# A change to a kernel

A Trainium2 kernel in raw Bass. Each change is traced through the code before it is run; then its result is given, and at the end why.

## The inputs

From the reference program:

~~~python
kernel_name = 'mk_seq_preln_d1_jaxref_r4_13ca23'
~~~

The reference program's inputs, by name, type and shape:

~~~text
L0_attn_x: float32 [8, 512, 256]
L0_attn_wq: float32 [256, 256]
L0_attn_wk: float32 [256, 256]
L0_attn_wv: float32 [256, 256]
L0_attn_wo: float32 [256, 256]
L0_attn_wg1: float32 [256, 128]
L0_attn_wg2: float32 [128, 256]
L0_attn_norm_w: float32 [256]
L0_ffn_centroids: float32 [8, 256]
L0_ffn_ln_g: float32 [8, 256]
L0_ffn_ln_b: float32 [8, 256]
L0_ffn_w1: float32 [8, 1024, 256]
L0_ffn_b1: float32 [8, 1024]
L0_ffn_w2: float32 [8, 256, 1024]
L0_ffn_b2: float32 [8, 256]
~~~

## The kernel

This version passes the check below. Parts that the changes do not touch are left out, as marked.

~~~python
from contextlib import ExitStack
from collections import namedtuple
import numpy as np
import concourse.bass as bass
from concourse import mybir
ALU = mybir.AluOpType
ACT = mybir.ActivationFunctionType
F32 = mybir.dt.float32
BF16 = mybir.dt.bfloat16
F32R = mybir.dt.float32r
I32 = mybir.dt.int32
U8 = mybir.dt.uint8
AX_X = mybir.AxisListType.X
P = 128
# ... lines 15 to 19 left out
def number(s):
    return s.half * s.of + s.par
def need(eng, sem, per, s, k):
    base = per * s.par + k + 1
    if not isinstance(s.half, int):
        eng.wait_ge(sem, s.half * (s.of * per) + base)
    elif s.of * per * s.half + base > 1:
        eng.wait_ge(sem, s.of * per * s.half + base)
# ... lines 28 to 30 left out
def build_program(nc, x, wq, wk, wv, wo, wg1, wg2, norm_w, centroids_t, ln_g, ln_b, w1_t, b1, w2_t, b2, out):
    NSEQ, T, D = x.shape
    G1 = wg1.shape[1]
    E = b2.shape[0]
    F = w1_t.shape[1] // (E * (D // P))
    TJ = T // P
    DC = D // P
    H = D // P
    NCH = H * TJ
    FC = F // P
# ... lines 41 to 45 left out
    MASKED = 5
# ... lines 47 to 51 left out
    EARLY = NSEQ - 3
    SLOTS = 4
    NA = 3 * SLOTS
    PAIRS = NCH // 2
    LAST = (TILES - 1) // SLOTS
    assert EARLY * T > E * (P - 1) + (NA - 1) * P
# ... lines 58 to 60 left out
    with ctx:
        def sb(name, shape, dt):
            return ctx.enter_context(nc.sbuf_tensor(name, shape, dt))
        def sem(name):
            return ctx.enter_context(nc.semaphore(name))
        w2_sb = sb("w2_sb", [P, E * FC * D], F32)
# ... lines 67 to 73 left out
            def take(self, n):
                self.at += n
                assert self.at <= self.end, (self.at, self.end)
                return arena[:, self.at - n:self.at]
# ... lines 78 to 81 left out
        x_sb = [lay.take(TJ * D) for _ in range(2)]
# ... lines 83 to 87 left out
        kq, decay, v_sb, gate, attn_t = ([None, None] for _ in range(5))
# ... lines 89 to 107 left out
        x_res = lay.take(TJ * D)
# ... lines 109 to 114 left out
        lay3 = Layout(0, dead_at)
        w1_now = [lay3.take(DC * F) for _ in range(SLOTS)]
        gathered = [lay3.take(RW + 2)[:, 0:RW] for _ in range(SLOTS)]
        h_sb = lay3.take(F)
        h_act = lay3.take(F)
# ... lines 120 to 130 left out
        rest_e = lay2.take(E)
        small = lay2.take(10 * E)
        ntile_i = lay2.take(2 * E).bitcast(I32)
        ge_f = lay2.take(TS * E)
        by_ge = lay2.take(TS * E)
# ... lines 136 to 148 stand in the diff
        b_col = sb("b_col", [P, E * DC], F32)
        b1_col = sb("b1_col", [P, E * FC], F32)
        aff = sb("aff", [P, TJ * E], F32)
        iota_e = sb("iota_e", [P, E], F32)
        iota_t = sb("iota_t", [P, TS], F32)
        iota_p = sb("iota_p", [P, 1], F32)
        minus_half = sb("minus_half", [P, 2 * TJ], F32)
        tile_expert = sb("tile_expert", [P, TS], I32)
# ... lines 157 to 167 left out
        bank_a = [ctx.enter_context(nc.psum_tensor(f"bank_a{i}", [P, 512], F32)) for i in range(2)]
# ... lines 169 to 172 left out
        s_xres = sem("xres_loaded")
        s_row_out = [sem(f"rows_stored{i}") for i in range(2)]
# ... lines 175 to 177 left out
        s_small = sem("small_loaded")
        s_w1 = [sem(f"w1_loaded{i}") for i in range(SLOTS)]
        s_w2 = sem("w2_loaded")
        s_b2 = sem("b2_loaded")
# ... lines 182 to 214 left out
        s_at0 = sem("attn_diag_set")
# ... lines 216 to 218 left out
        s_pick = sem("level_picked")
# ... lines 220 to 223 left out
        s_state = sem("state_ready")
        s_o = sem("o_done")
        s_og = sem("o_gated")
# ... lines 227 to 230 left out
        s_x1 = sem("x1_ready")
# ... lines 232 to 244 left out
        s_r = sem("tile_table_step")
        s_idx = sem("indices_ready")
        s_put = sem("put_ready")
        s_rows = [sem(f"rows_gathered{i}") for i in range(SLOTS)]
        s_zt = sem("z_transposed")
        s_xl = sem("xl_ready")
        s_h = sem("h_done")
        s_hb = sem("h_biased")
        s_hr = sem("h_ready")
# ... lines 254 to 256 left out
        s_out = [sem(f"rows_out{i}") for i in range(SLOTS)]
        s_mask = sem("mask_made")
        def tiles(buf, w=D):
            return buf.rearrange("p (j d) -> p j d", d=w)
# ... lines 261 to 271 left out
        def keys(buf, h=None):
            n = PAIRS if h is None else PAIRS // H
            return strided(buf, 0 if h is None else h * n * PAIR, [PAIR, n], [K_ODD - K_EVEN, 2], [1, P])
# ... lines 275 to 297 left out
        x_t = x.rearrange("b (j p) d -> b p j d", p=P)
        def seq_rows(ap, s):
            if isinstance(s.half, int):
                return ap[number(s)]
            return ap[bass.ds(number(s), 1)].squeeze(0)
        def need_apart(eng, sem, per, s, k):
            need(eng, sem, per, s, k)
            eng.sem_inc(s_held, 1)
        def column(buf, t):
            if isinstance(t.half, int):
                return buf[:, number(t):number(t) + 1]
            return buf[:, bass.ds(number(t), 1)]
# ... lines 310 to 313 left out
        def expert_of(t):
            if isinstance(t.half, int):
                return tile_expert[0:1, number(t):number(t) + 1]
            return tile_expert[0:1, bass.ds(number(t), 1)]
# ... lines 318 to 325 left out
        LAST_BUT_ONE, LAST_SEQ = Step(NSEQ // 2 - 1, 0, 2), Step(NSEQ // 2 - 1, 1, 2)
        def tile(n):
            return Step(n // SLOTS, n % SLOTS, SLOTS)
        def rounds(eng, turn):
            with eng.Fori(NA // SLOTS, LAST - 1) as r:
                for i in range(SLOTS):
                    turn(Step(r, i, SLOTS))
            for i in range((LAST - 1) * SLOTS, TILES):
                turn(Step(i // SLOTS, i % SLOTS, SLOTS))
        def exists(t):
            return not isinstance(t.half, int) or number(t) < TILES
        @block.sync
        def _(sp):
            sp.dma_start(tiles(x_sb[0]), x_t[0]).then_inc(s_x[0], 16)
            sp.dma_start(wk_sb.rearrange("p (c n) -> p c n", c=DC), wk.rearrange("(c p) n -> p c n", p=P)).then_inc(s_wqk, 16)
            sp.dma_start(wq_sb.rearrange("p (c n) -> p c n", c=DC), wq.rearrange("(c p) n -> p c n", p=P)).then_inc(s_wqk, 16)
            sp.dma_start(tiles(x_sb[1]), x_t[1]).then_inc(s_x[1], 16)
            sp.dma_start(wo_sb.rearrange("p (c n) -> p c n", c=DC), wo.rearrange("(c p) n -> p c n", p=P)).then_inc(s_wo_in, 16)
            sp.dma_start(norm_col[:, :], norm_w).then_inc(s_wo_in, 16)
            sp.dma_start(cent_sb[:, :], centroids_t).then_inc(s_small, 16)
            sp.dma_start(g_col[:, :], ln_g).then_inc(s_small, 16)
            sp.dma_start(b_col[:, :], ln_b).then_inc(s_small, 16)
            sp.dma_start(b1_col[:, :], b1).then_inc(s_small, 16)
            for e in range(E):
                w = slice(e * FC * D, (e + 1) * FC * D)
                sp.dma_start(w2_sb[:, w], w2_t[:, w]).then_inc(s_w2, 16)
            def step(a, b, c, nxt):
                ahead = before(nxt, -1) if nxt is not None else None
# ... lines 354 to 362 stand in the diff
                    need(sp, s_state, 5, c, 5)
                    need(sp, s_dz, H, b, H)
# ... lines 365 to 370 stand in the diff
                    sp.wait_ge(s_idx, 1 if number(t) < NA else 3)
                e = sp.value_load(expert_of(t), min_val=0, max_val=E - 1)
# ... lines 373 to 381 stand in the diff
            start_at_one(pool, [*s_ve.values(), *s_neg.values(), *s_rstd.values(), *s_shift.values(), s_sloti, s_tree, s_qk, s_q0, s_bscale])
            made = 0
            def own(ins):
                nonlocal made
# ... lines 386 to 400 left out
            pool.memset(skip[:, 0:NA], 0)
# ... lines 402 to 423 left out
            def norm(n, s):
                need_apart(pool, s_mom[n], TJ, s, TJ)
                pool.tensor_scalar(neg_mean[n][:, :], mom[n][:, :, 0], -1.0, None, ALU.mult).then_inc(s_neg[n], 1)
                pool.tensor_scalar(var_eps[n][:, :], mom[n][:, :, 1], EPS, None, ALU.add).then_inc(s_ve[n], 1)
# ... lines 428 to 432 left out
            def double_norm(s):
                need_apart(pool, s_mom["u"], TJ, s, TJ)
                pool.tensor_scalar(neg_mean["u"][:, :], mom["u"][:, :, 0], -1.0, None, ALU.mult).then_inc(s_neg["u"], 1)
                pool.tensor_scalar(var_eps["u"][:, 0:TJ], mom["u"][:, :, 1], EPS, None, ALU.add).then_inc(s_ve["u"], 1)
                pool.tensor_scalar(var_eps["u"][:, TJ:2 * TJ], mom["u"][:, :, 1], 1.0 + EPS, EPS * EPS, ALU.mult,
                                   ALU.add).then_inc(s_ve["u"], 1)
# ... lines 439 to 442 left out
                pool.tensor_tensor(shift["u"][:, :].rearrange("p (two j) -> p two j", two=2),
                                   neg_mean["u"][:, :].unsqueeze(1).broadcast_to([P, 2, TJ]),
                                   rstd["u"][:, :].rearrange("p (two j) -> p two j", two=2), ALU.mult).then_inc(s_shift["u"], 1)
                pool.tensor_scalar(base_scale[:, :], rstd["u"][:, 0:TJ], 1.0, None, ALU.add).then_inc(s_bscale, 1)
            def scatter_rows(c):
                n = number(c)
                need(pool, s_slot, 2, c, 2)
                pool.tensor_copy(slot_i[:, n * TJ:(n + 1) * TJ], slot_f[:, n * TJ:(n + 1) * TJ]).then_inc(s_sloti, 1)
                need_apart(pool, s_sloti, 1, c, 1)
                need_apart(pool, s_zn, TJ, c, TJ)
                need_apart(pool, s_base, TJ, c, TJ)
                need_apart(pool, s_alpha, 1, c, 1)
                for j in range(TJ):
                    t = n * TJ + j
# ... lines 457 to 473 stand in the diff
                    need(pool, s_f0, H, a, H)
                    need(pool, s_state, 5, before(a, 2), 5)
                    for l in range(1, LEVELS + 1):
                        if l > 1:
# ... lines 478 to 484 left out
                if c is not None:
# ... lines 486 to 489 left out
                if a is None:
                    need(pool, s_on, TJ, b, 0)
                    norm("o", b)
                if nxt is not None:
                    need(pool, s_xn, TJ, nxt, 0)
                    norm("x", nxt)
                if a is not None:
                    need(pool, s_o, 2, before(a, 2), 2)
                    pool.tensor_tensor(queries(kq[a.par]), q_raw.rearrange("p (m s) -> p m s", s=2 * P),
                                       tree(dec, 0).rearrange("p (m s) -> p m s", s=2 * P), ALU.mult).then_inc(s_q0, 1)
            def gather(n):
                p = n % SLOTS
                need(pool, s_yo, 1, Step(n // SLOTS - 1, p, SLOTS), 1)
                pool.indirect_dma_start(out=gathered[p].bitcast(I32), out_offset=None, in_=rows,
                                        in_offset=bass.IndirectOffsetOnAxis(ap=take_idx[:, n:n + 1], axis=0)).then_inc(s_rows[p], 16)
            def target(n):
                p = n % SLOTS
                pool.wait_ge(s_rows[p], 16 * (n // SLOTS) + 16)
                pool.tensor_scalar(put_of[:, n:n + 1], gathered[p][:, 2 * D + 1:2 * D + 2], skip[:, n:n + 1], None, ALU.add).then_inc(s_put, 1)
            def scatter(n):
                p = n % SLOTS
                pool.wait_ge(s_put, n + 1)
                need(pool, s_yo, 1, Step(n // SLOTS, p, SLOTS), 1)
                pool.indirect_dma_start(out=out, out_offset=bass.IndirectOffsetOnAxis(ap=put_of[:, n:n + 1], axis=0),
                                        in_=y_out[p], in_offset=None, bounds_check=N - 1, oob_is_err=False).then_inc(s_out[p], 16)
            def turn(n):
                target(n)
                if n + SLOTS < TILES:
                    pool.wait_ge(s_put, n + 1)
                    gather(n + SLOTS)
                scatter(n)
            norm("x", Step(0, 0, 2))
# ... lines 522 to 532 stand in the diff
            for n in range(NA - SLOTS, TILES):
                turn(n)
            for p in range(SLOTS):
                pool.wait_ge(s_out[p], 16 * ((TILES - p + SLOTS - 1) // SLOTS))
        @block.scalar
        def _(act):
            start_at_one(act, [s_wide, s_mix, s_xn, s_f, s_on, s_xnt, s_k, s_qs, s_g1, s_v, s_gate, s_kt, s_ont, s_x1t, s_alpha, s_zn, s_base, s_xl, s_hr])
# ... lines 540 to 552 left out
            def wide_pick(b, l):
                h = 2 ** l
                need(act, s_lev, H * LEVELS, b, H * l + H)
                if l == MASKED:
                    need(act, s_at0, H, b, H)
# ... lines 558 to 562 left out
            def normed(n, dst, src, s, j, done):
                act.activation(dst, tiles(src)[:, j], ACT.Identity, bias=shift[n][:, j:j + 1],
                               scale=rstd[n][:, j:j + 1]).then_inc(done, 1)
            def x_norm(a):
                need(act, s_shift["x"], 1, a, 1)
                need(act, s_tp, DC, a, 0)
                for j in range(TJ):
                    normed("x", tiles(xn)[:, j], x_sb[a.par], a, j, s_xn)
            def xn_copy(a, i):
# ... lines 572 to 574 left out
                copy(xn_t[:, i * T:(i + 1) * T], bank_a[i][:, :]).then_inc(s_xnt, 1)
            def k_sigmoid(a, h):
# ... lines 577 to 579 left out
                act.activation(keys(kq[a.par], h), split_chunks(bank_a[h][:, :]), ACT.Sigmoid).then_inc(s_k, 1)
# ... lines 581 to 586 left out
            def q_sigmoid(a, h):
# ... lines 588 to 591 left out
                act.activation(q_raw[:, h * T:(h + 1) * T], bank_a[h][:, :], ACT.Sigmoid).then_inc(s_qs, 1)
            def o_norm(c, j):
                need(act, s_shift["o"], 1, c, 1)
                normed("o", tiles(o_sb)[:, j], o_sb, c, j, s_on)
# ... lines 596 to 600 left out
            def g1_copy(a):
                need(act, s_g1z, 1, a, 1)
                copy(g1_t, bank_a[0][:, :]).then_inc(s_g1, 1)
# ... lines 604 to 613 left out
            def v_copy(a, i):
                if i == 0:
                    need(act, s_o, 2, before(a, 2), 2)
                need(act, s_vz, 2, a, i + 1)
                copy(v_sb[a.par][:, i * 512:(i + 1) * 512], bank_a[1 - i][:, :]).then_inc(s_v, 1)
            def gate_sigmoid(a, i):
                if i == 0:
                    need(act, s_og, 2, before(a, 2), 2)
                need(act, s_gz, 2, a, i + 1)
                act.activation(gate[a.par][:, i * 512:(i + 1) * 512], bank_a[1 - i][:, :], ACT.Sigmoid).then_inc(s_gate, 1)
            def alphas(c):
                need(act, s_best, 1, c, 1)
                act.activation(tiles(row_sb, RW)[:, :, 2 * D], aff_best[:, :], ACT.Sigmoid)
                n = number(c)
                copy(tiles(row_sb, RW)[:, :, 2 * D + 1], ids[:, n * TJ:(n + 1) * TJ]).then_inc(s_alpha, 1)
            def rows_of(c):
                need(act, s_shift["u"], 1, c, 1)
                need(act, s_bscale, 1, c, 1)
                n = number(c)
                if n > 0:
                    act.wait_ge(s_row_out[n > EARLY], 16 * TJ * (n - EARLY if n > EARLY else n))
                for j in range(TJ):
                    act.activation(tiles(row_sb, RW)[:, j, 0:D], tiles(x1)[:, j], ACT.Identity,
                                   bias=shift["u"][:, TJ + j:TJ + j + 1],
                                   scale=rstd["u"][:, TJ + j:TJ + j + 1]).then_inc(s_zn, 1)
                    act.activation(tiles(row_sb, RW)[:, j, D:2 * D], tiles(x1)[:, j], ACT.Identity,
                                   bias=shift["u"][:, j:j + 1], scale=base_scale[:, j:j + 1]).then_inc(s_base, 1)
            def step(a, b, c, nxt):
                def of(s, f, *args):
                    if s is not None:
# ... lines 644 to 651 left out
                if b is not None:
# ... lines 653 to 655 left out
                if b is not None:
# ... lines 657 to 659 left out
                of(a, k_sigmoid, 1)
                of(a, one_minus_k, 0)
                of(b, mix, 4, 0)
                of(a, q_sigmoid, 0)
                of(c, o_copy, 0)
# ... lines 665 to 670 stand in the diff
                of(b, wide_pick, 5)
                of(a, q_sigmoid, 1)
                of(b, wide_pick, 6)
                of(b, k_tok_copies)
                of(a, g1_copy)
                of(a, v_copy, 0)
                of(a, v_copy, 1)
# ... lines 678 to 683 stand in the diff
                of(c, rows_of)
                of(c, alphas)
            def gains(t):
                if isinstance(t.half, int):
                    act.wait_ge(s_idx, 1 if number(t) < NA else 3)
                e = act.value_load(expert_of(t), min_val=0, max_val=E - 1)
                need(act, s_zt, 1, t, 1)
                need(act, s_h, 2, before(t, 2), 2)
                for i in range(DC):
                    act.activation(xl_t[t.par % 2][:, i * P:(i + 1) * P], bank_b[0][:, i * P:(i + 1) * P], ACT.Identity,
                                   bias=b_col[:, bass.ds(e * DC + i, 1)], scale=g_col[:, bass.ds(e * DC + i, 1)]).then_inc(s_xl, 1)
            def relu(t):
                need(act, s_ye, 1, t, 0)
                for i in range(2):
                    need(act, s_hb, 2, t, i + 1)
                    w = slice(i * F // 2, (i + 1) * F // 2)
                    act.activation(h_act[:, w], h_sb[:, w], ACT.Relu).then_inc(s_hr, 1)
            def turn(t):
                relu(t)
                if exists(before(t, -2)):
# ... lines 704 to 727 stand in the diff
        def _(pe):
            start_at_one(pe, [s_tp, s_kz, s_qz, s_g1z, s_vz, s_gz, s_dz, s_lev, s_k7, s_kv, s_o, s_ot, s_y, s_t2, s_affz, s_rank, s_zt, s_h, s_ye])
            def level(b, l, h):
                buf = kq[b.par]
                if l == 0:
                    need(pe, s_q0, 1, b, 1)
                need(pe, s_mix, 2 * H * LEVELS, b, 2 * (H * l + h + 1))
                if l <= MASKED + 1:
                    need(pe, s_pick, 2 * MASKED, b, 2 * max(l - 1, 0))
# ... lines 737 to 740 left out
            def transposes(a, i):
                need(pe, s_xn, TJ, a, TJ)
                need(pe, s_at0, H, a, 0)
                for j in range(TJ):
                    m = pe.transpose(bank_a[i][:, j * P:(j + 1) * P], tiles(xn)[:, j, i * P:(i + 1) * P], ident[:, :])
# ... lines 746 to 749 left out
            def k_proj(a, h, i):
                need(pe, s_xnt, DC, a, max(h, i) + 1)
                m = channels(wk_sb, D, h, bank_a[h], i)
                if i == DC - 1:
                    m.then_inc(s_kz, 1)
            def q_proj(a, h, i):
                need(pe, s_k, H, a, h + 1)
                m = channels(wq_sb, D, h, bank_a[h], i)
                if i == DC - 1:
                    m.then_inc(s_qz, 1)
            def g1_proj(a, i):
                need(pe, s_q, H, a, 1)
                m = channels(wg1_sb, G1, 0, bank_a[0], i)
                if i == DC - 1:
                    m.then_inc(s_g1z, 1)
            def v_proj(a, half):
# ... lines 766 to 769 left out
                for j in range(2):
                    for i in range(DC):
                        t0 = i * T + (2 * half + j) * P
                        m = pe.matmul(bank_a[1 - half][:, j * D:(j + 1) * D], xn_t[:, t0:t0 + P], wv_sb[:, i * D:(i + 1) * D],
                                      start=(i == 0), stop=(i == DC - 1))
                m.then_inc(s_vz, 1)
            def gate_proj(a, half):
                need(pe, s_g1, 1, a, 1)
                need(pe, s_v, 2, a, half + 1)
                for j in range(2):
                    t0 = (2 * half + j) * P
                    m = pe.matmul(bank_a[1 - half][:, j * D:(j + 1) * D], g1_t[:, t0:t0 + P], wg2_sb[:, :], start=True, stop=True)
                m.then_inc(s_gz, 1)
            def diagonal(a, h):
                need(pe, s_qk, 1, a, 1)
                need(pe, s_gate, 2, a, h + 1)
                pe.matmul(bank_a[1 - h][:, :], ones[:, :], qk[:, h * T:(h + 1) * T], start=True, stop=True).then_inc(s_dz, 1)
            def k_transposes(b):
                need(pe, s_up, 2 * H * LEVELS, b, 2 * H * LEVELS)
                need(pe, s_og, 2, b, 0)
# ... lines 790 to 807 left out
            def outputs(b, half, between=None):
                need(pe, s_pick, 2 * MASKED, b, 2 * MASKED)
                need(pe, s_wide, 6, b, 6)
                need(pe, s_state, 5, b, 5)
                for c in (2 * half, 2 * half + 1):
                    for h in range(H):
# ... lines 814 to 820 left out
                        if (c % 2, h) == (1, H - 1):
                            m.then_inc(s_o, 1)
                        if between is not None:
                            between(2 * (c * H + h))
                            between(2 * (c * H + h) + 1)
            def o_transposes(c, i):
                if i == 0:
                    need(pe, s_aff, 1, c, 0)
                else:
                    need(pe, s_x1t, DC, c, 0)
                    need(pe, s_slot, 2, c, 0)
                for j in range(TJ):
                    need(pe, s_on, TJ, c, TJ if i else j + 1)
                    m = pe.transpose(bank_c[i][:, j * P:(j + 1) * P], tiles(o_sb)[:, j, i * P:(i + 1) * P], ident[:, :])
                m.then_inc(s_ot, 1)
# ... lines 836 to 843 left out
            def x1_transposes(c):
                need(pe, s_x1, 2, c, 2)
                for i in range(DC):
                    for j in range(TJ):
                        m = pe.transpose(bank_c[i][:, j * P:(j + 1) * P], tiles(x1)[:, j, i * P:(i + 1) * P], ident[:, :])
# ... lines 849 to 857 left out
            def ranks(c):
                need(pe, s_route, 6, c, 6)
                need(pe, s_x1t, DC, c, DC)
                if number(c) in (EARLY - 1, NSEQ - 1):
                    pe.matmul(bank_c[1][:, E * TJ:E * (TJ + 1)], ones[:, :], upto5[:, :, TJ], start=True, stop=True).then_inc(s_total, 1)
                pe.matmul(bank_c[1][:, 0:E * TJ], earlier, hot5[:, :, 1:TJ + 1], start=True, stop=False)
                pe.matmul(bank_c[1][:, 0:E * TJ], ones[:, :], upto5[:, :, 0:TJ], start=False, stop=True).then_inc(s_rank, 1)
            def step(a, b, c, nxt):
                def of(s, f, *args):
                    if s is not None:
                        f(s, *args)
                if b is not None and isinstance(b.half, int) and number(b) == 0:
                    pe.wait_ge(s_wo, DC)
                    pe.wait_ge(s_small, 64)
# ... lines 872 to 874 left out
                if c is not None and isinstance(c.half, int) and number(c) == 0:
# ... lines 876 to 880 left out
                if c is not None and number(c) > 0:
                    ranks(before(c, 1))
                of(a, k_proj, 0, 0)
                of(b, level, 1, 0)
# ... lines 885 to 890 stand in the diff
                of(a, q_proj, 0, 0)
                of(b, level, 3, 0)
                of(a, q_proj, 0, 1)
# ... lines 894 to 899 stand in the diff
                of(c, out_proj, 0, 0)
                of(b, level, 5, 0)
                of(c, out_proj, 0, 1)
                of(b, level, 5, 1)
                of(c, out_proj, 1, 0)
                of(b, level, 6, 0)
# ... lines 906 to 911 stand in the diff
                of(b, k_transposes)
                of(a, g1_proj, 1)
                of(b, key_values)
                of(a, v_proj, 0)
                of(a, v_proj, 1)
                of(a, gate_proj, 0)
                if a is None:
# ... lines 919 to 925 left out
                if b is not None:
                    outputs(b, 0, None if c is None else lambda n: affinity(c, n))
                of(a, diagonal, 1)
                of(b, outputs, 1)
            def z_transposes(t):
                p = t.par
                pe.wait_ge(s_rows[p], t.half * 16 + 16)
                need(pe, s_xl, DC, t, 0)
# ... lines 934 to 943 stand in the diff
                        m = pe.matmul(bank_a[k // 4][:, k % 4 * P:(k % 4 + 1) * P], w1_now[t.par][:, i * F + k * P:i * F + (k + 1) * P],
                                      xl_t[t.par % 2][:, i * P:(i + 1) * P], start=(i == 0), stop=(i == DC - 1))
                    if k % 4 == 3:
                        m.then_inc(s_h, 1)
            def down(t):
                p = t.par % 2
                if isinstance(t.half, int):
                    pe.wait_ge(s_idx, 1 if number(t) < NA else 3)
                e = pe.value_load(expert_of(t), min_val=0, max_val=E - 1)
                need(pe, s_yb, 1, before(t, 2), 1)
                for k in range(FC):
                    if k % 4 == 0:
                        need(pe, s_hr, 2, t, k // 4 + 1)
                    m = pe.matmul(bank_l[p][:, 0:D], h_act[:, k * P:(k + 1) * P], w2_sb[:, bass.ds(e * (FC * D) + k * D, D)],
                                  start=(k == 0), stop=(k == FC - 1))
                m.then_inc(s_ye, 1)
            def turn(t):
                if exists(before(t, -1)):
                    up(before(t, -1))
                if exists(before(t, -2)):
                    z_transposes(before(t, -2))
                down(t)
            pe.wait_ge(s_const, 1)
# ... lines 967 to 995 stand in the diff
        def _(dve):
            start_at_one(dve, [*s_stat.values(), *s_mom.values(), s_f0, s_q, s_up, s_pick, s_state, s_og,
                               s_x1, s_at0, s_aff, s_best, s_route, s_slot, s_hb, s_yb, s_yo])
            def sums(n, src, js):
                for j in js:
                    dve.bn_stats(stat[n][:, j, :], tiles(src)[:, j]).then_inc(s_stat[n], 1)
            def moments(n, s):
                need(dve, s_shift[n], 1, s, 0)
                for j in range(TJ):
                    need_apart(dve, s_stat[n], TJ, s, j + 1)
# ... lines 1006 to 1021 left out
            def pick(b, l):
                if l == 0:
                    need_apart(dve, s_at0, H, b, H)
                else:
                    need_apart(dve, s_pick, 2 * MASKED, b, 2 * l)
                for odd in range(2):
# ... lines 1028 to 1030 left out
                    dve.copy_predicated(picked(attn_t[b.par], l, odd), mask, scores.rearrange("p m (n h) -> p m n h", h=2 ** l)).then_inc(s_pick, 1)
            def attn_diagonal(a, h):
                need(dve, s_o, 2, before(a, 2), 2)
                need(dve, s_dz, H, a, h + 1)
                dve.tensor_tensor(attn_t[a.par][:, h * T:(h + 1) * T].rearrange("p (n t) -> p n t", t=P),
                                  bank_a[1 - h][:, :].rearrange("p (n t) -> p n t", t=P),
                                  ident[:, :].unsqueeze(1).broadcast_to([P, TJ, P]), ALU.mult).then_inc(s_at0, 1)
            def affinities(c):
                need(dve, s_rstd["u"], 1, c, 1)
                need(dve, s_affz, 1, c, 1)
                dve.tensor_tensor(by_e(aff[:, :]), by_e(bank_c[0][:, 0:TJ * E]),
                                  rstd["u"][:, 0:TJ].unsqueeze(2).broadcast_to([P, TJ, E]), ALU.mult).then_inc(s_aff, 1)
# ... lines 1043 to 1045 left out
            def route(c):
                def over_e(ap):
                    return ap.unsqueeze(2).broadcast_to([P, TJ, E])
                def over_j(ap):
                    return ap.unsqueeze(1).broadcast_to([P, TJ, E])
# ... lines 1051 to 1053 left out
                dve.scalar_tensor_tensor(out=by_e(is_max), in0=by_e(is_max), scalar=-float(E), in1=over_j(iota_e[:, :]),
                                         op0=ALU.mult, op1=ALU.add).then_inc(s_route, 1)
# ... lines 1056 to 1061 left out
                dve.scalar_tensor_tensor(out=hot5[:, :, 1:TJ + 1].rearrange("p e j -> p j e"), in0=over_j(iota_e[:, :]),
                                         scalar=-float(E), in1=over_e(first), op0=ALU.add, op1=ALU.is_equal).then_inc(s_route, 1)
                need(dve, s_route, 6, c, 5)
                dve.tensor_tensor_scan(out=upto, data0=carry, data1=hot, initial=0.0, op0=ALU.mult, op1=ALU.add).then_inc(s_route, 1)
# ... lines 1066 to 1084 left out
            def tile_experts(t0, n):
# ... lines 1086 to 1090 left out
                dve.tensor_copy(tile_expert[:, t0:t0 + n], picked_e).then_inc(s_idx, 1)
# ... lines 1092 to 1101 left out
            def early_tables():
                tile_counts(region_e, 0)
                tile_experts(0, NA)
                tile_rows(region_e, NA)
                dve.tensor_scalar(take_idx[:, 0:NA], column_of(4, NA), row_at[:, 1:2], None, ALU.add).then_inc(s_idx, 1)
                own(dve.tensor_scalar(t_upto, t_upto, float(NA), None, ALU.min))
                own(dve.tensor_tensor(rest_e[:, 1:E], t_upto[:, 1:E], t_upto[:, 0:E - 1], ALU.subtract))
                own(dve.tensor_copy(rest_e[:, 0:1], t_upto[:, 0:1]))
                own(dve.scalar_tensor_tensor(out=rest_e, in0=rest_e, scalar=float(P), in1=region_e, op0=ALU.mult, op1=ALU.add))
            def last_tables(part):
                n = TS - NA
                number_1, sum_last, row, last_row, beyond = (column_of(i, n) for i in (0, 3, 4, 5, 6))
                if part == 0:
                    tile_counts(rest_e, P - 1)
                    tile_experts(NA, n)
                elif part == 1:
                    tile_rows(rest_e, n)
                    own(dve.tensor_scalar(row, row, row_at[:, 1:2], None, ALU.add))
                else:
                    own(dve.tensor_tensor(d_last[:, 0:E - 1], end_e[:, 1:E], end_e[:, 0:E - 1], ALU.subtract))
                    own(dve.tensor_scalar(last_e[:, 0:1], end_e[:, 0:1], -1.0, None, ALU.add))
                    own(dve.tensor_tensor(table(by_ge, n), table(ge_f, n), over_tiles(d_last[:, 0:E - 1], n), ALU.mult))
                    own(dve.tensor_reduce(sum_last, table(by_ge, n), AX_X, ALU.add))
                    own(dve.tensor_scalar(last_row, sum_last, last_e[:, 0:1], None, ALU.add))
                    dve.tensor_tensor(take_idx[:, NA:TS], row, last_row, ALU.min).then_inc(s_idx, 1)
                    own(dve.scalar_tensor_tensor(out=beyond, in0=iota_t[:, 0:n], scalar=1.0, in1=number_1, op0=ALU.add, op1=ALU.subtract))
                    own(dve.scalar_tensor_tensor(out=row, in0=beyond, scalar=float(P), in1=row, op0=ALU.mult, op1=ALU.add))
                    own(dve.tensor_tensor(row, row, last_row, ALU.is_gt))
                    dve.tensor_scalar(skip[:, NA:TS], row, float(SKIP), None, ALU.mult).then_inc(s_idx, 1)
            def slots(c):
                n = number(c)
                need(dve, s_rank, 1, c, 1)
                if n in (EARLY - 1, NSEQ - 1):
# ... lines 1135 to 1139 left out
                dve.tensor_reduce(slot_f[:, n * TJ:(n + 1) * TJ], by_e(place), AX_X, ALU.add).then_inc(s_slot, 1)
            def centre():
                dve.wait_ge(s_csum, 1)
                cent = cent_sb[:, :].rearrange("p (c e) -> p c e", e=E)
                dve.scalar_tensor_tensor(out=cent, in0=bank_c[0][:, 0:E].unsqueeze(1).broadcast_to([P, DC, E]), scalar=-1.0 / D,
                                         in1=cent, op0=ALU.mult, op1=ALU.add).then_inc(s_cent, 1)
# ... lines 1146 to 1150 left out
            def q_mult(a, h):
                need(dve, s_qs, H, a, h + 1)
                dve.tensor_tensor(q_raw[:, h * T:(h + 1) * T], bank_a[h][:, :], q_raw[:, h * T:(h + 1) * T],
                                  ALU.mult).then_inc(s_q, 1)
            def residual(c, half):
                need(dve, s_y, 2, c, half + 1)
                if half == 0:
                    dve.wait_ge(s_xres, number(c) * 16 + 16)
# ... lines 1159 to 1162 left out
                dve.tensor_tensor(x1[:, w], bank_c[half][:, :], x_res[:, w], ALU.add).then_inc(s_x1, 1)
            def states(b):
                need(dve, s_kv, 2, b, 1)
                f7 = tree(decay[b.par], LEVELS)
                dve.tensor_copy(state[:, 0:D], bank_b[0][:, 0:D]).then_inc(s_state, 1)
                for c in range(1, TJ - 1):
                    for h in range(H):
                        n = c * H + h
                        if h == 0:
                            need(dve, s_state, 5, b, 2 * c - 1)
                        if n == 4:
                            need(dve, s_kv, 2, b, 2)
                        dve.scalar_tensor_tensor(out=state[:, n * P:(n + 1) * P], in0=state[:, (n - H) * P:(n - H + 1) * P],
                                                 scalar=f7[:, h * TJ + c:h * TJ + c + 1],
                                                 in1=bank_b[n // 4][:, n % 4 * P:(n % 4 + 1) * P],
                                                 op0=ALU.mult, op1=ALU.add).then_inc(s_state, 1)
            def gating(b, i):
                if i == 0:
                    need(dve, s_gate, 2, b, 2)
                    need(dve, s_ot, DC, b, 0)
                need(dve, s_o, 2, b, i + 1)
# ... lines 1184 to 1189 stand in the diff
                        f(s, *args)
                def output(b, affinities_of=None, diagonal_of=None):
                    of(diagonal_of, attn_diagonal, 0)
                    of(b, gating, 0)
                    if b is not None:
                        need(dve, s_og, 2, b, 1)
# ... lines 1196 to 1199 left out
                def level(l):
                    of(b, update, l, 0)
                    if 0 < l <= MASKED:
# ... lines 1203 to 1205 left out
                if c is not None and b is not None:
                    need(dve, s_og, 2, c, 2)
# ... lines 1208 to 1210 left out
                if c is not None and number(c) > 0:
# ... lines 1212 to 1220 left out
                if c is not None:
                    for half in range(2):
                        residual(c, half)
                        if a is None:
                            need(dve, s_x1, 2, c, half + 1)
                            sums("u", x1, (2 * half, 2 * half + 1))
                of(a, q_mult, 1)
                if c is not None:
                    if a is not None:
                        need(dve, s_x1, 2, c, 2)
                        sums("u", x1, range(TJ))
# ... lines 1232 to 1237 stand in the diff
                    sums("o", o_sb, (2, 3))
                    moments("o", b)
                    return
                of(b, states)
                of(nxt, x_stats)
                if nxt is None:
                    early_tables()
                if b is not None and c is None:
# ... lines 1246 to 1248 left out
                if b is None:
                    dve.wait_ge(s_mask, 1)
                    dve.tensor_copy(masks[:, :].rearrange("p (l m s) -> p l m s", m=PAIRS, s=HALF),
                                    mask_f.rearrange("p (l s) -> p l s", s=HALF).unsqueeze(2).broadcast_to([P, 2 * LEVELS, PAIRS, HALF])).then_inc(s_mask, 1)
                    dve.wait_ge(s_mask, 2)
            x_stats(Step(0, 0, 2))
            dve.wait_ge(s_wo_in, 32)
            for i in range(DC):
# ... lines 1257 to 1272 stand in the diff
                need(dve, s_ye, 1, t, 1)
                need(dve, s_yo, 1, t, 0)
                dve.tensor_tensor(y_sb, bank_l[p % 2][:, 0:D], b2_sb[:, bass.ds(e * D, D)], ALU.add).then_inc(s_yb, 1)
                need(dve, s_yb, 1, t, 1)
                if not isinstance(t.half, int) or t.half > 0:
                    dve.wait_ge(s_out[p], t.half * 16)
                dve.scalar_tensor_tensor(out=y_out[p], in0=y_sb, scalar=gathered[p][:, 2 * D:2 * D + 1],
                                         in1=gathered[p][:, D:2 * D], op0=ALU.mult, op1=ALU.add).then_inc(s_yo, 1)
            def turn(t):
                one = before(t, -1) if exists(before(t, -1)) else None
                if one is not None:
                    bias_h(one, 0)
                if not isinstance(t.half, int) or number(t) > 0:
                    finish(before(t, 1))
                if one is not None:
# ... lines 1288 to 1312 stand in the diff
def kernel(**inputs):
    import concourse.bacc as bacc
    from concourse.bass_utils import run_bass_kernel_spmd
    def columns(a):
# ... lines 1317 to 1322 left out
    E, F, D = g["ffn_w1"].shape
    arrays = {
# ... lines 1325 to 1331 left out
        "b2": g["ffn_b2"],
# ... lines 1333 to 1341 left out
~~~

## The check

Each version is built for the chip and then run in the instruction-level simulator with its race detector on. The run must end, and the outputs must be finite and agree with the reference within bounds. A version can fail by a data race, a semaphore race, a deadlock, NaN or inf, wrong values, a read of memory that it has not written, or a refusal by the build. The simulator fills memory that was never written with NaN and refuses most reads of bytes that still belong to an earlier tile.

## Change 1, to the kernel above

~~~diff
--- before.py
+++ after.py
@@ -136,13 +136,13 @@
         per_tile = lay2.take(7 * TS)
         k_mix = [sb(f"k_mix{i}", [P, PAIRS * P], F32)[:, :] for i in range(2)]
         b2_sb = lay3.take(E * D)
+        xl_t = [lay3.take(DC * P) for _ in range(2)]
         ident = sb("ident", [P, P], F32)
         ones = sb("ones", [P, P], F32)
         masks = sb("masks", [P, LEVELS * NCH * HALF], U8)
         y_out = [k_mix[i // 2][:, i % 2 * D:(i % 2 + 1) * D] for i in range(SLOTS)]
         over_masks = masks[:, :].bitcast(F32)
-        xl_t = [over_masks[:, i * DC * P:(i + 1) * DC * P] for i in range(2)]
-        y_sb = over_masks[:, 2 * DC * P:2 * DC * P + D]
+        y_sb = over_masks[:, 0:D]
         norm_col = sb("norm_col", [P, DC], F32)
         cent_sb = sb("cent_sb", [P, DC * E], F32)
         g_col = sb("g_col", [P, E * DC], F32)
@@ -354,9 +354,6 @@
                 if ahead is not None and number(ahead) < NSEQ:
                     need_apart(sp, s_xn, TJ, a, TJ)
                     sp.dma_start(tiles(x_sb[ahead.par]), seq_rows(x_t, ahead)).then_inc(s_x[ahead.par], 16)
-                if b is not None:
-                    need_apart(sp, s_x1, 2, b, 0)
-                    sp.dma_start(tiles(x_res), seq_rows(x_t, b)).then_inc(s_xres, 16)
                 if a is None:
                     need(sp, s_o, 2, c, 2)
                     need(sp, s_og, 2, c, 2)
@@ -365,6 +362,10 @@
                     need(sp, s_q0, 1, b, 1)
                     for n in range(SLOTS):
                         fetch_w1(tile(n))
+                    sp.dma_start(b2_sb, b2.rearrange("e f -> (e f)").partition_broadcast(P)).then_inc(s_b2, 16)
+                if b is not None:
+                    need_apart(sp, s_x1, 2, b, 0)
+                    sp.dma_start(tiles(x_res), seq_rows(x_t, b)).then_inc(s_xres, 16)
             def fetch_w1(t):
                 p = t.par
                 if isinstance(t.half, int):
@@ -373,9 +374,9 @@
                 need(sp, s_h, 2, before(t, SLOTS), 2)
                 sp.dma_start(w1_now[p], w1_t[:, bass.ds(e * (DC * F), DC * F)]).then_inc(s_w1[p], 16)
             pipeline(sp, step)
-            sp.dma_start(b2_sb, b2.rearrange("e f -> (e f)").partition_broadcast(P)).then_inc(s_b2, 16)
             for n in range(SLOTS, NA):
                 fetch_w1(tile(n))
+            sp.wait_ge(s_idx, 3)
             rounds(sp, fetch_w1)
         @block.gpsimd
         def _(pool):
@@ -457,17 +458,21 @@
                     pool.indirect_dma_start(out=rows, out_offset=bass.IndirectOffsetOnAxis(ap=slot_i[:, t:t + 1], axis=0),
                                             in_=tiles(row_sb, RW)[:, j].bitcast(I32), in_offset=None).then_inc(s_row_out[n >= EARLY], 16)
             def step(a, b, c, nxt):
+                if a is None:
+                    pool.wait_ge(s_idx, 2)
+                    need(pool, s_o, 2, c, 2)
+                    need(pool, s_og, 2, c, 2)
+                    need(pool, s_state, 5, c, 5)
+                    pool.wait_ge(s_row_out[0], 16 * TJ * EARLY)
+                    for n in range(2):
+                        gather(n)
                 if c is not None and b is not None:
                     need(pool, s_on, TJ, c, 0)
                     norm("o", c)
                 if c is not None and number(c) > 0:
                     scatter_rows(before(c, 1))
                 if a is None:
-                    pool.wait_ge(s_idx, 2)
-                    need(pool, s_o, 2, c, 2)
-                    need(pool, s_state, 5, c, 5)
-                    pool.wait_ge(s_row_out[0], 16 * TJ * EARLY)
-                    for n in range(SLOTS):
+                    for n in range(2, SLOTS):
                         gather(n)
                 if a is not None:
                     dec = decay[a.par]
@@ -522,11 +527,12 @@
             make_masks()
             pipeline(pool, step)
             scatter_rows(LAST_BUT_ONE)
+            turn(0)
             double_norm(LAST_SEQ)
-            for n in range(4):
+            for n in range(1, 5):
                 turn(n)
             scatter_rows(LAST_SEQ)
-            for n in range(4, NA - SLOTS):
+            for n in range(5, NA - SLOTS):
                 turn(n)
             pool.wait_ge(s_row_out[1], 16 * TJ * (NSEQ - EARLY))
             pool.wait_ge(s_idx, 5)
@@ -665,6 +671,9 @@
                 of(b, mix, 4, 1)
                 of(c, o_copy, 1)
                 of(a, one_minus_k, 1)
+                if a is None:
+                    act.wait_ge(s_small, 64)
+                    gains(tile(0))
                 for l in (5, 6):
                     for h in range(H):
                         of(b, mix, l, h)
@@ -678,6 +687,8 @@
                 of(a, gate_sigmoid, 0)
                 of(c, x1_copies)
                 of(a, gate_sigmoid, 1)
+                if a is None:
+                    relu(tile(0))
                 of(nxt, x_norm)
                 of(a, mix, 0, 0)
                 of(a, mix, 0, 1)
@@ -704,24 +715,21 @@
                     gains(before(t, -2))
             x_norm(Step(0, 0, 2))
             pipeline(act, step)
-            act.wait_ge(s_small, 64)
-            need(act, s_pick, 2 * MASKED, LAST_SEQ, 2 * MASKED)
-            gains(tile(0))
             gains(tile(1))
             for j in range(TJ):
                 o_norm(LAST_SEQ, j)
-            relu(tile(0))
+            gains(tile(2))
+            relu(tile(1))
             for i in range(DC):
                 o_copy(LAST_SEQ, i)
-            gains(tile(2))
-            turn(tile(1))
-            relu(tile(2))
+            gains(tile(3))
+            turn(tile(2))
             x1_copies(LAST_SEQ)
-            gains(tile(4))
+            turn(tile(3))
             rows_of(LAST_SEQ)
-            turn(tile(3))
+            turn(tile(4))
             alphas(LAST_SEQ)
-            for n in range(4, NA):
+            for n in range(5, NA):
                 turn(tile(n))
             rounds(act, turn)
         @block.tensor
@@ -885,6 +893,9 @@
                 of(a, k_proj, 0, 1)
                 of(b, level, 1, 1)
                 of(a, k_proj, 1, 0)
+                if a is None:
+                    need(pe, s_og, 2, c, 2)
+                    z_transposes(tile(0))
                 of(b, level, 2, 0)
                 of(a, k_proj, 1, 1)
                 of(b, level, 2, 1)
@@ -894,6 +905,9 @@
                 of(b, level, 3, 1)
                 of(c, o_transposes, 0)
                 of(c, o_transposes, 1)
+                if a is None:
+                    need(pe, s_at0, H, b, H)
+                    up(tile(0), range(FC // 2))
                 of(b, level, 4, 0)
                 of(a, q_proj, 1, 0)
                 of(b, level, 4, 1)
@@ -906,6 +920,8 @@
                 of(c, out_proj, 1, 1)
                 of(b, level, 6, 1)
                 of(a, q_proj, 1, 1)
+                if a is None:
+                    up(tile(0), range(FC // 2, FC))
                 if b is None:
                     pe.wait_ge(s_wvg, 48)
                 of(a, g1_proj, 0)
@@ -934,10 +950,10 @@
                 for i in range(DC):
                     m = pe.transpose(bank_b[0][:, i * P:(i + 1) * P], gathered[p][:, i * P:(i + 1) * P], ident[:, :])
                 m.then_inc(s_zt, 1)
-            def up(t):
+            def up(t, ks=range(FC)):
                 need(pe, s_xl, DC, t, DC)
                 pe.wait_ge(s_w1[t.par], t.half * 16 + 16)
-                for k in range(FC):
+                for k in ks:
                     if k % 4 == 0:
                         need(pe, s_hb, 2, before(t, 1), k // 4 + 1)
                     for i in range(DC):
@@ -967,29 +983,29 @@
             pe.wait_ge(s_wqk, 32)
             pipeline(pe, step)
             c = LAST_SEQ
-            need(pe, s_og, 2, c, 2)
-            z_transposes(tile(0))
+            need(pe, s_og, 2, c, 1)
             z_transposes(tile(1))
-            ranks(LAST_BUT_ONE)
-            need(pe, s_at0, H, c, H)
-            up(tile(0))
-            o_transposes(c, 0)
-            o_transposes(c, 1)
             pe.wait_ge(s_w2, 16 * E)
             need(pe, s_pick, 2 * MASKED, c, 2 * MASKED)
             need(pe, s_wide, 6, c, 6)
-            turn(tile(0))
+            down(tile(0))
+            ranks(LAST_BUT_ONE)
+            up(tile(1))
+            z_transposes(tile(2))
+            o_transposes(c, 0)
+            o_transposes(c, 1)
+            turn(tile(1))
             for half in range(2):
                 for j in range(2):
                     out_proj(c, half, j)
-            turn(tile(1))
+            turn(tile(2))
             x1_transposes(c)
-            turn(tile(2))
+            turn(tile(3))
             for n in range(DC * TJ):
                 affinity(c, n)
-            turn(tile(3))
+            turn(tile(4))
             ranks(c)
-            for n in range(4, NA):
+            for n in range(5, NA):
                 turn(tile(n))
             rounds(pe, turn)
         @block.vector
@@ -1184,6 +1200,16 @@
                 w = slice(i * 512, i * 512 + 512)
                 dve.scalar_tensor_tensor(out=o_sb[:, w], in0=bank_b[i][:, :], scalar=QSCALE, in1=gate[b.par][:, w],
                                          op0=ALU.mult, op1=ALU.mult).then_inc(s_og, 1)
+            def bias_h(t, n):
+                if isinstance(t.half, int) and n == 0:
+                    dve.wait_ge(s_idx, 1 if number(t) < NA else 3)
+                e = dve.value_load(expert_of(t), min_val=0, max_val=E - 1)
+                need(dve, s_hr, 2, t, 0)
+                need(dve, s_h, 2, t, n + 1)
+                b = b1_col[:, bass.ds(e * FC + n * FC // 2, FC // 2)]
+                dve.tensor_tensor(h_sb[:, n * 512:(n + 1) * 512].rearrange("p (k t) -> p k t", t=P),
+                                  bank_a[n][:, :].rearrange("p (k t) -> p k t", t=P),
+                                  b.unsqueeze(2).broadcast_to([P, FC // 2, P]), ALU.add).then_inc(s_hb, 1)
             def step(a, b, c, nxt):
                 def of(s, f, *args):
                     if s is not None:
@@ -1232,6 +1258,8 @@
                     moments("u", c)
                 if a is None:
                     states(b)
+                    for n in range(2):
+                        bias_h(tile(0), n)
                     output(b, c)
                     route(c)
                     need(dve, s_og, 2, b, 2)
@@ -1257,16 +1285,6 @@
                 dve.tensor_scalar(wo_sb[:, i * D:(i + 1) * D], wo_sb[:, i * D:(i + 1) * D], norm_col[:, i:i + 1], None,
                                   ALU.mult).then_inc(s_wo, 1)
             pipeline(dve, step)
-            def bias_h(t, n):
-                if isinstance(t.half, int) and n == 0:
-                    dve.wait_ge(s_idx, 1 if number(t) < NA else 3)
-                e = dve.value_load(expert_of(t), min_val=0, max_val=E - 1)
-                need(dve, s_hr, 2, t, 0)
-                need(dve, s_h, 2, t, n + 1)
-                b = b1_col[:, bass.ds(e * FC + n * FC // 2, FC // 2)]
-                dve.tensor_tensor(h_sb[:, n * 512:(n + 1) * 512].rearrange("p (k t) -> p k t", t=P),
-                                  bank_a[n][:, :].rearrange("p (k t) -> p k t", t=P),
-                                  b.unsqueeze(2).broadcast_to([P, FC // 2, P]), ALU.add).then_inc(s_hb, 1)
             def finish(t):
                 p = t.par
                 e = dve.value_load(expert_of(t), min_val=0, max_val=E - 1)
@@ -1288,25 +1306,28 @@
                     bias_h(one, 1)
             c = LAST_SEQ
             slots(LAST_BUT_ONE)
+            bias_h(tile(1), 0)
+            dve.wait_ge(s_b2, 16)
+            need(dve, s_pick, 2 * MASKED, c, 2 * MASKED)
+            finish(tile(0))
+            bias_h(tile(1), 1)
             for n in range(2):
-                bias_h(tile(0), n)
-            turn(tile(0))
+                bias_h(tile(2), n)
             for half in range(2):
                 residual(c, half)
                 need(dve, s_x1, 2, c, half + 1)
                 sums("u", x1, (2 * half, 2 * half + 1))
             moments("u", c)
-            dve.wait_ge(s_b2, 16)
-            turn(tile(1))
             turn(tile(2))
+            turn(tile(3))
             affinities(c)
             route(c)
-            turn(tile(3))
+            turn(tile(4))
             slots(c)
             for part in range(3):
-                turn(tile(4 + part))
+                turn(tile(5 + part))
                 last_tables(part)
-            for n in range(7, NA):
+            for n in range(8, NA):
                 turn(tile(n))
             rounds(dve, turn)
             finish(tile(TILES - 1))
~~~

### Trace

**Step 1. Hunks in order.**
- 136: `xl_t` leaves `over_masks` for `lay3`, after `b2_sb`; `y_sb` becomes `over_masks[:, 0:D]`.
- 354/365: SP's `x_res` load moves behind the `a is None` block; the `b2_sb` load joins that block.
- 373: the old b2 load goes; `sp.wait_ge(s_idx, 3)` precedes `rounds`.
- 457: Pool hoists gathers 0 and 1, with a new `s_og` wait; gathers 2 and 3 stay.
- 522: Pool tail becomes `turn(0)`, `double_norm`, turns 1–4, `scatter_rows(LAST_SEQ)`, turns 5 onward.
- 665/678/704: ACT runs `gains(tile(0))` and `relu(tile(0))` in the last step; its tail shifts, and an `s_pick` wait goes.
- 885–967: PE runs z(0) and both halves of up(0) in the step; the tail shifts, and `s_og` for LAST drops from 2 to 1.
- 1184–1288: DVE's `bias_h` is defined earlier, `bias_h(tile(0))` moves into the step, and `finish(0)` is explicit.

**Step 2. Names and repetition.** `fetch_w1`, `gains`, `relu`, `z_transposes`, `up` and `bias_h` are closures bound before each `pipeline(...)` call. The block uses b and c as LAST_SEQ and LAST_BUT_ONE. DVE's `states(b)` and Pool's `need(pool, s_o, 2, c, 2)` would fail with b or c None, so exactly one step has a None.

**Step 3. Tile counts per engine.** Let u be up and z be z_transposes.
- PE: z0, u0 | z1, down0, u1, z2, then turn1 (u2, z3, down1), turn2 (u3, z4, down2), and so on.
- ACT: gains0, relu0 | gains1, gains2, relu1, gains3, turn2 (relu2, gains4), and so on.
- DVE: bias0 | bias1 first half, finish0, bias1 second half, bias2, turn2 (bias3, finish1), and so on; the parts use turns 5, 6, 7, then 8–11.
- Pool turns: 0, 1–4, 5–7, 8 onward.
Each tile appears once per engine, in order, so the cumulative counts in `need` match.

**Step 4. `xl_t` in `lay3`: are those bytes dead when gains(0) writes them?** What lies under them is not printed. The adjacent `b2_sb` needs SP's waits: `s_o`, `s_og`, `s_state` of c, `s_dz` of b, `s_q0` of b. gains(0) waits on `s_zt`. PE raised it after z(0), which followed `s_rows[0]`; Pool issued gather 0 only after `s_o`, `s_og` and `s_state` of c. PE's own order puts z(0) after the diagonal matmuls, and level 0 waited on `s_q0`. The same set is inherited. `h_sb` and `h_act` inherit it through `s_h` and `s_hb`. The `lay3` total cannot be formed; `take` asserts its end.

**Step 5. The removed `s_pick` wait on ACT.** It guarded `xl_t` inside `masks`. The new `xl_t` is elsewhere. `y_sb` still lies in `masks`, and DVE waits `need(dve, s_pick, 2 * MASKED, c, 2 * MASKED)` before `finish(tile(0))`.

**Step 6. Does z(0) collide in `bank_b[0]`?** Gating of c reads it; `need(pe, s_og, 2, c, 2)` directly before z(0) orders that. The next known user is k_transposes(b), whose overwrite must follow gains(0)'s reads. up(0) waits `need(pe, s_xl, DC, t, DC)` before level 4, so every later PE write follows gains(0). Only levels 2 and 3 and the o_transposes lie between; the latter write `bank_c`. The level body is left out, but level 0 already runs while c's gating may still read `bank_b`.

**Step 7. z(1) with `s_og` only 1.** Gating i reads `bank_b[i]`, so count 1 covers `bank_b[0]`, the only bank z_transposes writes. Also `need(pe, s_xl, DC, t, 0)` covers gains(0). The weaker wait is enough for this bank.

**Step 8. up(0) in `bank_a`.** The previous reader is attn_diagonal of b, closed by `need(pe, s_at0, H, b, H)`. With a None no projection writes `bank_a`. up(0) issues k 0–3 into bank 0 and 4–7 into bank 1; bias_h waits s_h 1 then 2. For tile −1, `need` gives -8+6+2+1 = 1 at most, so no wait is emitted. up(1) waits `s_hb` of tile 0.

**Step 9. down(0).** It writes `bank_l[0]` after the `s_pick` and `s_wide` waits, and reads `w2_sb` after `s_w2`. `y_out[0]` overlays `k_mix`; finish(0) waits `s_ye`, which PE raises after all level matmuls (PE matmuls complete in order).

**Step 10. Can the last step deadlock?** Pool's gather needs s_idx 2, raised by `early_tables` in the step before, plus gating of c, which needs nothing from Pool's later work. `s_row_out[0]` counts sequences up to NSEQ−4, scattered in the preceding step. The hoisted gather lost only waits implied by `norm("o", c)` and scatter_rows; the former's ordering on gating is restored by `s_og`. ACT has o_copy(c) and mix 4 before gains(0); PE's o_transposes precede up(0), and mix 5 follows gains(0) while level 5 follows up's first half. relu(0) follows k_tok_copies, which feeds `states(b)`, which precedes bias_h(0). No cycle.

**Step 11. The tail.** ranks(LAST_BUT_ONE) follows down(0), which needs relu(0). DVE's slots then runs, and o_transposes(c, 1) needing `s_slot` follows ranks. bias1 needs u1, which needs gains1, which needs z1. u2 needs gains2 and bias1; finish0 lies between the bias1 halves and needs down0 and b2, both earlier. out_proj follows down1, whose relu1 precedes o_copy. z4 needs gather 4, issued in Pool turn(0) before `double_norm(LAST_SEQ)`; that ordering is what prevents a cycle. z5 needs gather 5, after double_norm, and `moments("u", c)` precedes DVE turn(2), whose finish1 supplies `s_yo`. Pool turn(4) waits finish4, in DVE turn(5), after slots(c); none of these wait for scatter_rows(LAST_SEQ).

**Step 12. SP.** The later `x_res` load waits `s_x1` of c, which uses the earlier load. `s_idx` 3 comes after DVE turn(5); tiles up to 11 are fetched already, so no cycle follows, and the dynamic rounds now see a written `tile_expert`. The b1 and gain columns reach DVE and ACT behind `act.wait_ge(s_small, 64)`.

**Step 13. Weighing.** No fault appears. The riskiest access is gains(0) writing `xl_t` and reading `bank_b[0]` mid-step; it is closed by the gather waits carried through `s_zt` and by up(0)'s `s_xl` wait. Remaining doubt is the unprinted layout under gathers 0 and 1 and `lay3`'s end. The forecast is a pass.

Verdict before the run: it passes the check (chance of passing: 80 in 100).

### Result

The version passed the check. It also gave the right result on a Trainium2 chip.

## Why change 1 passed

A near version failed with a data race:

~~~text
RaceCondition: Single-core race (core 0)
READ(tile_expert) without proper synchronization with prior op WRITE(tile_expert) which is DVE instruction #757, but this READ is only synchronized with DVE instructions through #748.
Prior Instruction I-9702 : DVE TensorCopy wait:S[tile_table_step]>=30 out=[dt.int32@tile_expert_set+12:[[40, 128], [1, 28]]] in=[dt.float32@arena_set+31412:[[33808, 128], [1, 28]]]  update:S[indices_ready]++1
Current Instruction I-317 :  SP TensorLoad out=[R[SP_tmp_load_tile_expert_310]] in=[dt.int32@tile_expert_set:R[SP_tmp_315][[40, 1], [1, 1]], dt.int32@tile_expert_set:R[SP_tpb_base_hi][[40, 1], [1, 1]]] 
~~~

From that version to this one:

~~~diff
--- before.py
+++ after.py
@@ -377,4 +377,5 @@
             for n in range(SLOTS, NA):
                 fetch_w1(tile(n))
+            sp.wait_ge(s_idx, 3)
             rounds(sp, fetch_w1)
         @block.gpsimd
~~~

The easiest place to break is SP's read of `tile_expert` for tile 12. In `fetch_w1` the `s_idx` wait sits under `isinstance(t.half, int)`, so inside the `Fori` of `rounds` it is not emitted. `sp.value_load(expert_of(t), ...)` comes before `need(sp, s_h, 2, before(t, SLOTS), 2)`, so that wait for tile 8 cannot help. The last earlier wait is tile 11's, on `s_h` of tile 7. `up(tile 7)` needs `s_hb` of tile 6.

Before change 1, `last_tables(0)` followed `turn(tile(4))`, and `bias_h` of tile 6 ran later, in `turn(tile(5))`. The chain therefore covered the table write. Now `last_tables(0)` follows `turn(tile(5))`, after that `bias_h`. `sp.wait_ge(s_idx, 3)` closes the gap: `tile_experts(NA, n)` makes the third increment.

The near version lacks only that line. Its message names the pair: a DVE copy of 28 columns at offset 12 (NA to TS, 40 wide), #757, and SP's register-addressed TensorLoad, synchronized only through #748, likely the second half of tile 6's `bias_h`. The deciding rule, from the message and the code, is that a cross-engine read needs a wait reaching its producer.

The trace in hindsight. The forecast was right. One clause of step 11 is false: the place of Pool `turn(0)` before `double_norm(LAST_SEQ)` is not what prevents a cycle. As printed, `double_norm` waits for `moments("u", c)`, which needs nothing of PE beyond `out_proj` and what PE issues before it, and PE issues `out_proj` before the `turn(tile(2))` that holds z4, so gather 4 after `double_norm` would close no cycle either. The conclusion that there is none stands. Step 12 decided it: it places `s_idx` 3 after DVE `turn(5)`, finds no cycle, and says the dynamic rounds see a written `tile_expert`. It does not show why the wait became necessary: the one-turn shift of `last_tables`, and the load standing before the `s_h` wait. Step 13 names `xl_t` and `bank_b[0]` as riskiest instead.

Steps 4 and 6 rested partly on the left-out arena layout and `level` body. The simulator pass settles the layout and the `lay3` total as the check sees them; the chip gave the right result as well.

To carry over. When a table write moves one loop turn later on its engine, recheck every register-indexed read on other engines whose explicit wait is emitted only for static indices. Count which producer instruction the last wait before the load, not after it, actually reaches.
